# A change to a kernel

A Trainium2 kernel in Tile for eight cores. Each change is traced through the code before it is run; then its result is given, and at the end why.

## The inputs

From the reference program:

~~~python
kernel_name = 'mk_xattn_ffn_d1_seqx_r2_0ca223'
~~~

The reference program's inputs, by name, type and shape, before any split over the cores:

~~~text
x: bfloat16 [4, 1024, 1024]
ctx_1024: bfloat16 [4, 1024, 512]
L0_xattn_in_proj_w: bfloat16 [1024, 512]
L0_xattn_conv_w: bfloat16 [1024, 4]
L0_xattn_conv_b: bfloat16 [1024]
L0_xattn_x_proj_w: bfloat16 [64, 1024]
L0_xattn_dt_proj_w: bfloat16 [1024, 32]
L0_xattn_dt_proj_b: bfloat16 [1024]
L0_xattn_A_log: bfloat16 [1024, 16]
L0_xattn_D: bfloat16 [1024]
L0_ffn_W_base: bfloat16 [1024, 1024]
L0_ffn_b_base: bfloat16 [1024]
L0_ffn_W_router: bfloat16 [8, 1024]
L0_ffn_A_w: bfloat16 [8, 8, 1024]
L0_ffn_B_w: bfloat16 [8, 1024, 8]
~~~

## The kernel

This version passes the check below.

~~~python
from contextlib import ExitStack
from concourse import mybir, bass
from concourse.libnrt import PhysicalAddress, get_dma_mask_from_physical, logical_to_physical_core_id
AF = mybir.ActivationFunctionType
ALU = mybir.AluOpType
ET = mybir.EngineType
bf = mybir.dt.bfloat16
f32 = mybir.dt.float32
CHUNKS = [512, 256, 256]
STARTS = [0, 512, 768]
L = 1024
P = 128
def input_shard_spec():
    b = ("core_a", "core_b")
    return {
        "x": (b, None, None),
        "ctx_1024": (b, None, None),
        "L0_xattn_in_proj_w": ("hbm", None),
        "L0_xattn_conv_w": ("hbm", None),
        "L0_xattn_conv_b": ("hbm",),
        "L0_xattn_x_proj_w": (None, "hbm"),
        "L0_xattn_dt_proj_w": ("hbm", None),
        "L0_xattn_dt_proj_b": ("hbm",),
        "L0_xattn_A_log": ("hbm", None),
        "L0_xattn_D": ("hbm",),
    }
def kernel(tc, ins, outs):
    with ExitStack() as ctx:
        _body(ctx, tc, ins, outs)
def _body(ctx, tc, ins, outs):
    nc = tc.nc
    out = outs[0]
    x = ins["x"]
    NCH = len(CHUNKS)
    TM = max(CHUNKS)
    pid = nc.sync.partition_id()
    pid2 = nc.partition_id(engines={ET.SP, ET.Pool})
    hs = nc.sync.snap(pid % 2)
    hn = nc.sync.snap(1 - hs)
    hp_ = nc.tensor.snap(nc.tensor.partition_id() % 2)
    cst = ctx.enter_context(tc.sbuf_pool(name="cst", bufs=1))
    pa = ctx.enter_context(tc.sbuf_pool(name="pa", bufs=4))
    ph = ctx.enter_context(tc.sbuf_pool(name="ph", bufs=6))
    pc = ctx.enter_context(tc.sbuf_pool(name="pc", bufs=1))
    pw = ctx.enter_context(tc.sbuf_pool(name="pw", bufs=1))
    p2 = ctx.enter_context(tc.sbuf_pool(name="p2", bufs=2))
    psd = ctx.enter_context(tc.psum_pool(name="psd", bufs=2))
    psy = ctx.enter_context(tc.psum_pool(name="psy", bufs=2))
    psm = ctx.enter_context(tc.psum_pool(name="psm", bufs=2))
    def mm(out, lhsT, rhs, start, stop):
        nc.tensor.matmul(out, lhsT=lhsT, rhs=rhs, start=start, stop=stop, skip_group_check=True)
    wz = ph.tile([P, 512], bf, name="wz", tag="h")
    nc.vector.memset(wz[:], 0.0)
    wact = cst.tile([P, 2], f32, name="wact")
    nc.vector.memset(wact[:], 0.0)
    def pe_warm(n):
        wp = psm.tile([P, 512], f32, name="wp", tag="m")
        for _ in range(n):
            mm(wp[:], wz[:, 0:P], wz[:], True, True)
    def act_table(func):
        nc.scalar.activation(out=wact[:, 1:2], in_=wact[:, 0:1], func=func)
    ident = cst.tile([P, P], bf, name="ident")
    nc.gpsimd.memset(ident[:], 1.0)
    nc.gpsimd.affine_select(out=ident[:], in_=ident[:], pattern=[[1, P]], compare_op=ALU.is_equal,
                            fill=0.0, base=0, channel_multiplier=-1)
    ones = cst.tile([P, P], bf, name="ones")
    nc.vector.memset(ones[:], 1.0 / 1024.0)
    mhalf = cst.tile([P, 1], f32, name="mhalf")
    nc.vector.memset(mhalf[:], -0.5)
    al16 = cst.tile([P, 4, 16], bf, name="al16")
    nc.scalar.dma_start(out=al16[:], in_=ins["L0_xattn_A_log"][:, :].rearrange("(j p) n -> p j n", p=P))
    ipn = ph.tile([P, 4, 512], bf, name="ipn", tag="h")
    nc.sync.dma_start(out=ipn[:], in_=ins["L0_xattn_in_proj_w"][:, :].rearrange("(j p) d -> p j d", p=P))
    ctxn = [ph.tile([P, 4, 512], bf, name=f"ctxn{g}", tag="h") for g in range(2)]
    def ctx_load(g, n=1):
        nc.sync.dma_start(out=ctxn[g // 2][:, (g % 2) * 2:(g % 2) * 2 + 2 * n, :],
                          in_=ins["ctx_1024"][0, g * 256:(g + n) * 256, :].rearrange("(j p) d -> p j d", p=P))
    ctx_load(0)
    cw16 = cst.tile([P, 4, 4], bf, name="cw16")
    nc.sync.dma_start(out=cw16[:], in_=ins["L0_xattn_conv_w"][:, :].rearrange("(j p) k -> p j k", p=P))
    ctx_load(1)
    cb16 = cst.tile([P, 4], bf, name="cb16")
    nc.sync.dma_start(out=cb16[:], in_=ins["L0_xattn_conv_b"][:].rearrange("(j p) -> p j", p=P))
    xpn = p2.tile([64, 512], bf, name="xpn", tag="ot")
    nc.sync.dma_start(out=xpn[:], in_=ins["L0_xattn_x_proj_w"][:, :])
    dtn = cst.tile([P, 4, 32], bf, name="dtn")
    nc.sync.dma_start(out=dtn[:], in_=ins["L0_xattn_dt_proj_w"][:, :].rearrange("(j p) r -> p j r", p=P))
    db16 = cst.tile([P, 4], bf, name="db16")
    nc.sync.dma_start(out=db16[:], in_=ins["L0_xattn_dt_proj_b"][:].rearrange("(j p) -> p j", p=P))
    D16 = cst.tile([P, 4], bf, name="D16")
    nc.sync.dma_start(out=D16[:], in_=ins["L0_xattn_D"][:].rearrange("(j p) -> p j", p=P))
    ctx_load(2, 2)
    sz = cst.tile([P, 4, L], bf, name="sz")
    for j in range(4):
        nc.sync.dma_start(out=sz[:, j, :], in_=x[0, bass.ds(hs * 512 + j * P, P), :])
    ZR = P * 2048
    ZMAP = [0, 0, 0, 0, 0, 1, 2, 3]
    zer = ph.tile([P, 2048], bf, name="zer", tag="h")
    nc.gpsimd.memset(zer[:], 0.0)
    zreg = [nc.dram_tensor(f"zt{i}", [ZR + 2048], bf) for i in range(4)]
    zts = [zreg[k] for k in ZMAP]
    cds = nc.dram_tensor("cds", [16, L], bf)
    def zfill(i):
        nc.sync.dma_start(out=zreg[i][0:ZR].rearrange("(p f) -> p f", p=P), in_=zer[:])
    xnat = cst.tile([P, 4, 1024], bf, name="xnat")
    blk = 0
    blkof = {}
    for c in range(NCH):
        nb = CHUNKS[c] // 256
        for k in range(nb):
            blkof[(c, k)] = blk
            blk += 1
    def xnat_load(c, k):
        r0 = STARTS[c] + k * 128
        rows = bass.ds(hs * (CHUNKS[c] // 2) + r0, 128)
        b = blkof[(c, k)]
        nc.sync.dma_start(out=xnat[:, b, 0:512], in_=x[0, rows, bass.ds(hs * 512, 512)])
        nc.sync.dma_start(out=xnat[:, b, 512:1024], in_=x[0, rows, bass.ds(hn * 512, 512)])
    cbf = cst.tile([P, 4], f32, name="cbf")
    dbf = cst.tile([P, 4], f32, name="dbf")
    def casts():
        nc.vector.tensor_copy(out=cbf[:], in_=cb16[:])
        nc.vector.tensor_copy(out=dbf[:], in_=db16[:])
    Af = cst.tile([P, 4, 16], f32, name="Af")
    def a_prep():
        nc.scalar.activation(out=Af[:], in_=al16[:], func=AF.Exp)
        nc.vector.tensor_scalar(out=Af[:], in0=Af[:], scalar1=-1.0, scalar2=None, op0=ALU.mult)
    def evac(eng, out, in_):
        if eng == "A":
            nc.scalar.activation(out=out, in_=in_, func=AF.Copy)
        else:
            nc.vector.tensor_copy(out=out, in_=in_)
    cdg = cst.tile([P, 16, P], bf, name="cdg")
    nc.gpsimd.affine_select(out=cdg[:], in_=cw16[:].rearrange("p j k -> p (j k)").unsqueeze(2).to_broadcast([P, 16, P]),
                            pattern=[[0, 16], [1, P]], compare_op=ALU.is_equal, fill=0.0, base=0, channel_multiplier=-1)
    Ddg = cst.tile([P, 4, P], bf, name="Ddg")
    nc.gpsimd.affine_select(out=Ddg[:], in_=D16[:].unsqueeze(2).to_broadcast([P, 4, P]),
                            pattern=[[0, 4], [1, P]], compare_op=ALU.is_equal, fill=0.0, base=0, channel_multiplier=-1)
    ipT = cst.tile([P, 4, 512], bf, name="ipT")
    def ip_tr():
        pt = psd.tile([P, 4, 512], bf, name="pti", tag="db")
        for dk in range(4):
            for j in range(4):
                nc.tensor.transpose(pt[:, dk, j * P:(j + 1) * P], ipn[:, j, dk * P:(dk + 1) * P], ident[:])
        evac("D", ipT[:, 0:2, :], pt[:, 0:2, :])
        evac("A", ipT[:, 2:4, :], pt[:, 2:4, :])
    ctxT = pw.tile([P, 4, L], bf, name="ctxT", tag="wt")
    def ctx_tr(g, e0, e1):
        for d2 in range(2):
            pt = psm.tile([P, 2, 2, P], bf, name="pt2", tag="m")
            for d in range(2):
                dk = d2 * 2 + d
                for j in range(2):
                    nc.tensor.transpose(pt[:, d, j, :], ctxn[g // 2][:, (g % 2) * 2 + j, dk * P:(dk + 1) * P], ident[:])
            evac(e1 if d2 else e0, ctxT[:, d2 * 2:d2 * 2 + 2, g * 256:(g + 1) * 256], pt[:].rearrange("p d j t -> p d (j t)"))
    xpT = cst.tile([P, 4, 64], bf, name="xpT")
    dtT = cst.tile([32, 512], bf, name="dtT")
    def small_tr():
        pt = psm.tile([P, 4, 64], bf, name="pt3", tag="m")
        for j in range(4):
            nc.tensor.transpose(pt[:, j, :], xpn[:, j * P:(j + 1) * P], ident[0:64, 0:64])
        evac("D", xpT[:], pt[:])
        pt = psm.tile([32, 512], bf, name="pt4", tag="m")
        for j in range(4):
            nc.tensor.transpose(pt[:, j * P:(j + 1) * P], dtn[:, j, :], ident[:])
        evac("D", dtT[:], pt[:])
    zst = cst.tile([P, 4, 2, 6], f32, name="zst")
    zmv = cst.tile([P, 4, 2], f32, name="zmv")
    zrs = cst.tile([P, 4], f32, name="zrs")
    znb = cst.tile([P, 4], f32, name="znb")
    def z_stats(js):
        for j in js:
            for k in range(2):
                nc.vector.bn_stats(out=zst[:, j, k, :], in_=sz[:, j, k * 512:(k + 1) * 512])
            nc.vector.bn_aggr(out=zmv[:, j, :], in_=zst[:, j, :, :])
    def z_fin():
        nc.vector.tensor_scalar(out=zrs[:], in0=zmv[:, :, 1], scalar1=1e-5, scalar2=None, op0=ALU.add)
        nc.gpsimd.tensor_tensor(out=zrs[:], in0=zrs[:], in1=mhalf[:, 0:1].to_broadcast([P, 4]), op=ALU.pow)
    def z_fin2():
        nc.vector.scalar_tensor_tensor(out=znb[:], in0=zmv[:, :, 0], scalar=-1.0, in1=zrs[:], op0=ALU.mult, op1=ALU.mult)
    def z_silu(js):
        for j in js:
            nc.scalar.activation(out=sz[:, j, :], in_=sz[:, j, :], func=AF.Silu, scale=zrs[:, j:j + 1], bias=znb[:, j:j + 1])
    xdr = cst.tile([64, L], bf, name="xdr")
    ya = [cst.tile([P, 4, CHUNKS[c] // 2], bf, name=f"ya{c}") for c in range(NCH)]
    gat = nc.dram_tensor("gat", [4, L, 1024], bf)
    WTH = {}
    def wt_alloc():
        WTH["w"] = WT = pw.tile([P, 8, 1097], bf, name="WT", tag="wt")
        nc.gpsimd.memset(WT[:, :, 1096:1097], -1.0 / 1024.0)
    Bw = cst.tile([66, 1024], bf, name="Bw")
    CSb = cst.tile([P, 72], f32, name="CSb")
    nsend = 2 * sum(c // 256 for c in CHUNKS)
    cc = ctx.enter_context(tc.collective(
        replica_groups=[list(range(8))],
        shared_outs=[xdr[:], gat[:, :, :]] + [t[:] for t in ya], sems=3 + 2 * NCH + 2))
    sem_x = cc.sems[0:3]
    sem_y = cc.sems[3:3 + NCH]
    sem_o = cc.sems[3 + NCH:]
    def dest(arm, peer):
        me = arm.logical % 8
        dphys = logical_to_physical_core_id(arm.logical - me + peer, arm.node_id_4 & 1, trn_type="TRN2")
        dpa = PhysicalAddress.from_phys(dphys)
        return dict(pid=dpa.pnc, routing_id=dpa.rid, dma_engine_mask=get_dma_mask_from_physical(arm.pa.phys, dphys))
    S = [dict() for _ in range(NCH)]
    u = cst.tile([P, 4, L], bf, name="u")
    dl = cst.tile([P, 4, L], bf, name="dl")
    xT = cst.tile([P, 8, 512], bf, name="xT")
    XI, XD, DU, DG = {}, {}, {}, {}
    def fe_alloc(g):
        XI[g] = xin = ph.tile([P, 4, 515], bf, name="xin", tag="h")
        if g == 0:
            nc.gpsimd.memset(xin[:, :, 0:3], 0.0)
        else:
            nc.gpsimd.tensor_copy(out=xin[:, :, 0:3], in_=halo[:])
    HL = cst.tile([P, 4, 16], bf, name="HL")
    halo = cst.tile([P, 4, 3], bf, name="halo")
    def fe_in(g, o, N, ets, engs):
        c0 = g * 512
        for et in ets:
            pi = psm.tile([P, N], f32, name="pi", tag="m")
            for dk in range(4):
                mm(pi[:], ipT[:, dk, et * P:(et + 1) * P], ctxT[:, dk, c0 + o:c0 + o + N], dk == 0, dk == 3)
            evac(engs[et % 2], XI[g][:, et, 3 + o:3 + o + N], pi[:])
    def fe_in0(hf, pool, tag, engs):
        o = hf * 256
        tiles = [pool.tile([P, 2, 256], f32, name="pi0", tag=tag) for _ in range(2)]
        for q in range(2):
            for e in range(2):
                et = q * 2 + e
                for dk in range(4):
                    mm(tiles[q][:, e, :], ipT[:, dk, et * P:(et + 1) * P], ctxT[:, dk, o:o + 256], dk == 0 and e == 0, False)
            evac(engs[q], XI[0][:, q * 2:q * 2 + 2, 3 + o:259 + o], tiles[q][:])
    def fe_conv0(hf, pool, tag):
        o = hf * 256
        tiles = [pool.tile([P, 2, 256], f32, name="pv0", tag=tag) for _ in range(2)]
        for et in range(4):
            pv = tiles[et // 2]
            for k in range(4):
                mm(pv[:, et % 2, :], cdg[:, et * 4 + k, :], XI[0][:, et, o + k:o + k + 256], k == 0 and et % 2 == 0, False)
        for et in range(4):
            nc.scalar.activation(out=u[:, et, o:o + 256], in_=tiles[et // 2][:, et % 2, :], func=AF.Silu, bias=cbf[:, et:et + 1])
    def fe_dt0(hf, pool, tag):
        o = hf * 256
        tiles = [pool.tile([P, 2, 256], f32, name="pd0", tag=tag) for _ in range(2)]
        for et in range(4):
            pd = tiles[et // 2][:, et % 2, :]
            mm(pd, dtT[:, et * P:(et + 1) * P], XD[0][0:32, o:o + 256], et % 2 == 0, False)
            mm(pd, dtT[:, et * P:(et + 1) * P], xdr[0:32, o:o + 256], False, False)
        for et in range(4):
            nc.scalar.activation(out=dl[:, et, o:o + 256], in_=tiles[et // 2][:, et % 2, :], func=AF.Softplus, bias=dbf[:, et:et + 1])
    def fe_halo():
        nc.gpsimd.tensor_copy(out=halo[:], in_=XI[0][:, :, 512:515])
    def fe_conv(g, o, N, ets):
        c0 = g * 512 + o
        for et in ets:
            pv = psm.tile([P, N], f32, name="pv", tag="m")
            for k in range(4):
                mm(pv[:], cdg[:, et * 4 + k, :], XI[g][:, et, o + k:o + k + N], k == 0, k == 3)
            nc.scalar.activation(out=u[:, et, c0:c0 + N], in_=pv[:], func=AF.Silu, bias=cbf[:, et:et + 1])
    def fe_xd(g, o, N):
        c0 = g * 512 + o
        px = psm.tile([64, N], f32, name="px", tag="m")
        for et in range(4):
            mm(px[:], xpT[:, et, :], u[:, et, c0:c0 + N], et == 0, et == 3)
        if g not in XD:
            XD[g] = p2.tile([64, 512], bf, name="xd", tag="xd", bufs=1)
        evac("D" if g == 0 else "A", XD[g][:, o:o + N], px[:])
    def fe_send(g, o, N, si):
        c0 = g * 512 + o
        for arm in tc.SwitchCoreId([ET.Pool], n=256):
            me = arm.logical % 8
            cc.remote_dma(xdr[:, c0:c0 + N], XD[g][:, o:o + N], remote_sem=sem_x[si], **dest(arm, me ^ 1))
    def fe_recv(g, o, N, si):
        c0 = g * 512 + o
        cc.wait_inc(sem_x[si], 16, acquire=[xdr[:, c0:c0 + N]])
    def fe_bsum(g):
        c0 = g * 512
        XD["bc"] = bc = p2.tile([64, 512], bf, name="bc", tag="bc", bufs=1)
        nc.vector.tensor_tensor(out=bc[32:64, :], in0=XD[g][32:64, :], in1=xdr[32:64, c0:c0 + 512], op=ALU.add)
    def fe_cst(g):
        c0 = g * 512
        nc.sync.dma_start(out=cds[:, c0:c0 + 512], in_=XD["bc"][48:64, :])
    def fe_c(cs):
        for c in cs:
            T, cc0 = CHUNKS[c], STARTS[c]
            S[c]["Cb"] = Cb = pc.tile([P, 16, T], bf, name="Cb", tag=["Cb0", "Cb1", "Cb0"][c])
            q = 2048 // T
            for n in range(0, 16, q):
                nc.sync.dma_start(out=Cb[:, n:n + q, :], in_=cds[n:n + q, cc0:cc0 + T].unsqueeze(0).to_broadcast([P, q, T]))
    def fe_bdma(js):
        bc = XD["bc"]
        for j in js:
            dst = zts[j][0:P * 2049].rearrange("(p f) -> p f", f=2049)[:, 0:2048].rearrange("p (n t) -> n p t", t=P)[:, :, 0]
            nc.sync.dma_start(out=dst, in_=bc[32:48, (j % 4) * P:(j % 4 + 1) * P])
    def fe_bload(js):
        for j in js:
            DG[j] = dg = pc.tile([P, 2048], bf, name="dg", tag=f"dg{j % 6}")
            nc.sync.dma_start(out=dg[:], in_=zts[j][0:ZR].rearrange("(p f) -> p f", p=P))
    def fe_bt(hf):
        pb = psm.tile([P, 2, 64], f32, name="pb", tag="m")
        for j in range(2):
            o = (hf * 2 + j) * P
            mm(pb[:, j, :], XD[0][:, o:o + P], ident[0:64, 0:64], j == 0, False)
            mm(pb[:, j, :], xdr[:, o:o + P], ident[0:64, 0:64], False, True)
        XD["BT", hf] = BT = p2.tile([P, 2, 16], bf, name="BT", tag="BT")
        nc.vector.tensor_copy(out=BT[:], in_=pb[:, :, 32:48])
        for j in range(2):
            DG[hf * 2 + j] = pc.tile([P, 2048], bf, name="dg", tag=f"dg{hf * 2 + j}")
    def fe_bsel(hf, n, w):
        BT = XD["BT", hf]
        for j in range(2):
            nc.gpsimd.affine_select(out=DG[hf * 2 + j][:, n * P:(n + w) * P].rearrange("p (n t) -> p n t", t=P),
                                    in_=BT[:, j, n:n + w].unsqueeze(2).to_broadcast([P, w, P]),
                                    pattern=[[0, w], [1, P]], compare_op=ALU.is_equal, fill=0.0, base=0, channel_multiplier=-1)
    def fe_dt(g, o, N):
        c0 = g * 512 + o
        for et in range(4):
            pd = psm.tile([P, N], f32, name="pd", tag="m")
            mm(pd[:], dtT[:, et * P:(et + 1) * P], XD[g][0:32, o:o + N], True, False)
            mm(pd[:], dtT[:, et * P:(et + 1) * P], xdr[0:32, c0:c0 + N], False, True)
            nc.scalar.activation(out=dl[:, et, c0:c0 + N], in_=pd[:], func=AF.Softplus, bias=dbf[:, et:et + 1])
    def fe_du(g, o, N):
        c0 = g * 512 + o
        if g not in DU:
            DU[g] = ph.tile([P, 4, 512], bf, name="du", tag="h")
        for et in range(4):
            nc.vector.tensor_tensor(out=DU[g][:, et, o:o + N], in0=dl[:, et, c0:c0 + N], in1=u[:, et, c0:c0 + N], op=ALU.mult)
    def fe_xT(g, j0, eng):
        pt = psm.tile([P, 2, 512], bf, name="ptx", tag="m")
        for j in range(2):
            for et in range(4):
                nc.tensor.transpose(pt[:, j, et * P:(et + 1) * P], DU[g][:, et, (j0 + j) * P:(j0 + j + 1) * P], ident[:])
        evac(eng, xT[:, g * 4 + j0:g * 4 + j0 + 2, :], pt[:])
    def fe_ac(c):
        if c > 0:
            c0 = STARTS[c]
            S[c]["ac"] = ac = p2.tile([P, 4, 16], f32, name="ac", tag="ac")
            nc.vector.tensor_tensor(out=ac[:], in0=Af[:], in1=dl[:, :, c0:c0 + 1].to_broadcast([P, 4, 16]), op=ALU.mult)
            nc.scalar.activation(out=ac[:], in_=ac[:], func=AF.Exp)
    def sc_alloc(c):
        S[c]["yg"] = pw.tile([P, 2, 4, CHUNKS[c] // 2], bf, name="yg", tag=f"yg{c}")
    PIECES = []
    for c in range(NCH):
        nn = 2048 // CHUNKS[c]
        for et in range(4):
            for n0 in range(0, 16, nn):
                PIECES.append((c, et, n0, nn))
    NP = len(PIECES)
    AT, HT, HP, PY = {}, {}, {}, {}
    def p_clear(i):
        if i >= NP:
            return
        c, et, n0, nn = PIECES[i]
        AT[i] = pa.tile([P, nn, CHUNKS[c]], f32, name="a", tag="a")
        nc.gpsimd.memset(AT[i][:, :, 0:1], 0.0)
    def p_exp(i):
        if i >= NP:
            return
        c, et, n0, nn = PIECES[i]
        T = CHUNKS[c]
        for n in range(nn):
            nc.scalar.activation(out=AT[i][:, n, 1:T], in_=dl[:, et, STARTS[c] + 1:STARTS[c] + T], func=AF.Exp, scale=Af[:, et, n0 + n:n0 + n + 1])
    def hp_tile(c, et):
        if (c, et) not in HP:
            HP[(c, et)] = p2.tile([P, 16], bf, name="hp", tag="hp", bufs=6)
        return HP[(c, et)]
    def p_carry(i):
        c, et, n0, nn = PIECES[i]
        if c == NCH - 1:
            return
        T = CHUNKS[c]
        if i >= HL_FROM:
            hp = hp_tile(c + 1, et)
            nc.vector.tensor_tensor(out=hp[:, n0:n0 + nn].unsqueeze(2), in0=S[c + 1]["ac"][:, et, n0:n0 + nn].unsqueeze(2),
                                    in1=HT[i][:, :, T - 1:T], op=ALU.mult)
        else:
            nc.vector.tensor_copy(out=HL[:, et, n0:n0 + nn].unsqueeze(2), in_=HT[i][:, :, T - 1:T])
    def p_late_carry():
        for et in range((HL_FROM + 3) // 4):
            n1 = min(16, (HL_FROM - et * 4) * 4)
            hp = hp_tile(1, et)
            nc.vector.tensor_tensor(out=hp[:, 0:n1], in0=S[1]["ac"][:, et, 0:n1], in1=HL[:, et, 0:n1], op=ALU.mult)
    def p_scan(i, hf):
        c, et, n0, nn = PIECES[i]
        T = CHUNKS[c]
        nb, hn_, per = T // P, nn // 2, 512 // T
        if hf == 0:
            HT[i] = ph.tile([P, nn, T], bf, name="h", tag="h")
        db = psd.tile([P, hn_, T], f32, name="db", tag="db")
        for b in range(2):
            nA = n0 + hf * hn_ + b * per
            for j in range(nb):
                mm(db[:, b * per:(b + 1) * per, j * P:(j + 1) * P], xT[:, STARTS[c] // P + j, et * P:(et + 1) * P],
                   DG[STARTS[c] // P + j][:, nA * P:(nA + per) * P], j == 0, False)
            if c > 0:
                mm(db[:, b * per:(b + 1) * per, 0:1], ident[:], HP[(c, et)][:, nA:nA + per].unsqueeze(2), False, True)
        nc.vector.tensor_tensor_scan(
            out=HT[i][:, hf * hn_:(hf + 1) * hn_, :].rearrange("p n t -> p (n t)"),
            data0=AT[i][:, hf * hn_:(hf + 1) * hn_, :].rearrange("p n t -> p (n t)"),
            data1=db[:].rearrange("p n t -> p (n t)"), initial=0.0, op0=ALU.mult, op1=ALU.add)
    def p_mul(i):
        c, et, n0, nn = PIECES[i]
        T = CHUNKS[c]
        h = HT[i]
        eng = nc.vector if i in DVE_MUL else nc.gpsimd
        eng.tensor_tensor(out=h[:], in0=h[:], in1=S[c]["Cb"][:, n0:n0 + nn, :], op=ALU.mult)
    def p_sum(i):
        if not 0 <= i < NP:
            return
        c, et, n0, nn = PIECES[i]
        T = CHUNKS[c]
        if n0 == 0:
            PY[(c, et)] = py = psy.tile([P, T], f32, name="py", tag="y")
            mm(py[:], Ddg[:, et, :], u[:, et, STARTS[c]:STARTS[c] + T], True, False)
        py = PY[(c, et)]
        for n in range(nn):
            mm(py[:], ident[:], HT[i][:, n, :], False, n0 + n == 15)
    def p_gate(i):
        if not 0 <= i < NP:
            return
        c, et, n0, nn = PIECES[i]
        T, c0 = CHUNKS[c], STARTS[c]
        if n0 + nn == 16:
            nc.vector.tensor_tensor(out=S[c]["yg"][:, :, et, :], in0=PY[(c, et)][:].rearrange("p (a t) -> p a t", a=2),
                                    in1=sz[:, et, c0:c0 + T].rearrange("p (a t) -> p a t", a=2), op=ALU.mult)
    def ysl(c, i, t0, t1):
        if i < 4:
            return S[c]["yg"][:, bass.ds(hp_, 1), i, t0:t1].rearrange("p a t -> p (a t)")
        return ya[c][:, i - 4, t0:t1]
    def y_send(c):
        yg = S[c]["yg"]
        for arm in tc.SwitchCoreId([ET.Pool], n=256):
            me = arm.logical % 8
            cc.remote_dma(ya[c][:], yg[:, 1 - me % 2, :, :], remote_sem=sem_y[c], **dest(arm, me ^ 1))
    WS = {}
    def w_load(half):
        hv0 = hs if half == 0 else hn
        WS[half] = wn = pc.tile([P, 4, 1024], bf, name="wn", tag="Cb1")
        for j2 in range(2):
            r = bass.ds(hv0 * 512 + j2 * 256, 256)
            for q, hv in ((0, hs), (1, hn)):
                nc.sync.dma_start(out=wn[:, j2 * 2:j2 * 2 + 2, q * 512:(q + 1) * 512],
                                  in_=ins["L0_ffn_W_base"][r, bass.ds(hv * 512, 512)].rearrange("(j p) d -> p j d", p=P))
    def w_tr(jp):
        WT = WTH["w"]
        wn = WS[jp // 2]
        j0 = (jp % 2) * 2
        for k2 in range(2):
            pt = psm.tile([P, 4, 256], bf, name="ptw", tag="m")
            for k in range(4):
                for j in range(2):
                    nc.tensor.transpose(pt[:, k, j * P:(j + 1) * P], wn[:, j0 + j, (k2 * 4 + k) * P:(k2 * 4 + k + 1) * P], ident[:])
            evac("A", WT[:, k2 * 4:k2 * 4 + 4, jp * 256:(jp + 1) * 256], pt[:])
    def wr_load():
        WS["ran"] = ran = pc.tile([72, 1024], bf, name="ran", tag="dg4")
        for q, hv in ((0, hs), (1, hn)):
            nc.sync.dma_start(out=ran[0:8, q * 512:(q + 1) * 512], in_=ins["L0_ffn_W_router"][:, bass.ds(hv * 512, 512)])
            nc.sync.dma_start(out=ran[8:72, q * 512:(q + 1) * 512],
                              in_=ins["L0_ffn_A_w"][:, :, bass.ds(hv * 512, 512)].rearrange("e r d -> (e r) d"))
        WS["bwn"] = bwn = pc.tile([P, 8, 8, 8], bf, name="bwn", tag="dg5")
        for e in range(8):
            for q, hv in ((0, hs), (1, hn)):
                nc.sync.dma_start(out=bwn[:, q * 4:(q + 1) * 4, e, :],
                                  in_=ins["L0_ffn_B_w"][e, bass.ds(hv * 512, 512), :].rearrange("(j p) r -> p j r", p=P))
        for q, hv in ((0, hs), (1, hn)):
            nc.sync.dma_start(out=Bw[64:65, q * 512:(q + 1) * 512], in_=ins["L0_ffn_b_base"][bass.ds(hv * 512, 512)].unsqueeze(0))
    def wr_tr():
        WT = WTH["w"]
        ran, bwn = WS["ran"], WS["bwn"]
        pt = psm.tile([P, 8, 72], bf, name="ptr", tag="m")
        for k in range(8):
            nc.tensor.transpose(pt[:, k, :], ran[:, k * P:(k + 1) * P], ident[0:72, 0:72])
        evac("A", WT[:, :, 1024:1096], pt[:])
        pt = psm.tile([64, 8, P], bf, name="ptb", tag="m")
        for ob in range(8):
            nc.tensor.transpose(pt[:, ob, :], bwn[:, ob, :, :].rearrange("p e r -> p (e r)"), ident[:])
        nc.scalar.activation(out=Bw[0:64, :], in_=pt[:].rearrange("p a b -> p (a b)"), func=AF.Copy, scale=2.0)
    def w_cs():
        WT = WTH["w"]
        cs = p2.tile([1, 1024], bf, name="cs", tag="ot")
        for g in range(2):
            pcs = psm.tile([P, 512], f32, name="pcs", tag="m")
            for k in range(8):
                mm(pcs[:], ones[:], WT[:, k, g * 512:(g + 1) * 512], k == 0, k == 7)
            nc.scalar.activation(out=cs[:, g * 512:(g + 1) * 512], in_=pcs[0:1, :], func=AF.Copy, scale=1024.0)
        nc.sync.dma_start(out=Bw[65:66, :], in_=cs[:])
        pcs = psm.tile([P, 72], f32, name="pcs2", tag="m")
        for k in range(8):
            mm(pcs[:], ones[:], WT[:, k, 1024:1096], k == 0, k == 7)
        nc.scalar.activation(out=CSb[:], in_=pcs[:], func=AF.Copy, scale=1024.0)
    F = {}
    def ffn_x2(c, k, sqe="A"):
        b = blkof[(c, k)]
        f = F[(c, k)] = {}
        if k == 0:
            cc.wait_inc(sem_y[c], 16, acquire=[ya[c][:]])
        f["x2"] = x2 = p2.tile([P, 8, P], bf, name="x2", tag="x2", bufs=1)
        f["sq"] = sq = p2.tile([P, 8, P], bf, name="sq", tag="sq", bufs=1)
        for g in range(2):
            pp = psm.tile([P, 4, P], f32, name="pp", tag="m")
            for i in range(4):
                mm(pp[:, i, :], xnat[:, b, (g * 4 + i) * P:(g * 4 + i + 1) * P], ident[:], i == 0, False)
            for i in range(4):
                mm(pp[:, i, :], ident[:], ysl(c, g * 4 + i, k * P, (k + 1) * P), False, i == 3)
            evac("A", x2[:, g * 4:(g + 1) * 4, :], pp[:])
            if sqe == "A":
                nc.scalar.activation(out=sq[:, g * 4:(g + 1) * 4, :], in_=pp[:], func=AF.Square)
            else:
                nc.vector.tensor_tensor(out=sq[:, g * 4:(g + 1) * 4, :], in0=x2[:, g * 4:(g + 1) * 4, :], in1=x2[:, g * 4:(g + 1) * 4, :], op=ALU.mult)
    def ffn_pr(c, k):
        WT = WTH["w"]
        f = F[(c, k)]
        x2, sq = f["x2"], f["sq"]
        pr = psm.tile([P, 74], f32, name="pr", tag="m")
        for i in range(8):
            mm(pr[:, 0:73], x2[:, i, :], WT[:, i, 1024:1097], i == 0, False)
        for i in range(8):
            mm(pr[:, 73:74], sq[:, i, :], ones[:, 0:1], False, i == 7)
        ra = p2.tile([P, 74], f32, name="ra", tag="ra")
        nc.vector.tensor_copy(out=ra[:], in_=pr[:])
        nm = ra[:, 72:73]
        va = p2.tile([P, 2], f32, name="va", tag="va")
        nc.vector.scalar_tensor_tensor(out=va[:, 0:1], in0=nm, scalar=nm, in1=ra[:, 73:74], op0=ALU.mult, op1=ALU.subtract)
        nc.vector.tensor_scalar(out=va[:, 0:1], in0=va[:, 0:1], scalar1=0.0, scalar2=-1.0, op0=ALU.min, op1=ALU.mult)
        nc.vector.tensor_scalar(out=va[:, 0:1], in0=va[:, 0:1], scalar1=1e-5, scalar2=None, op0=ALU.add)
        lc = p2.tile([P, 72], f32, name="lc", tag="lc")
        nc.vector.scalar_tensor_tensor(out=lc[:], in0=CSb[:], scalar=nm, in1=ra[:, 0:72], op0=ALU.mult, op1=ALU.add)
        m8 = p2.tile([P, 8], f32, name="m8", tag="m8")
        nc.vector.max(out=m8[:], in_=lc[:, 0:8])
        gw = p2.tile([P, 8], f32, name="gw", tag="gw")
        nc.vector.tensor_scalar(out=gw[:], in0=lc[:, 0:8], scalar1=m8[:, 0:1], scalar2=None, op0=ALU.subtract)
        f["gw"], f["m8"], f["lc"], f["rs"], f["nm"], f["va"] = gw, m8, lc, va[:, 1:2], nm, va
    def ffn_rs(c, k):
        f = F[(c, k)]
        nc.gpsimd.tensor_tensor(out=f["rs"], in0=f["va"][:, 0:1], in1=mhalf[:], op=ALU.pow)
    def ffn_exp(c, k):
        f = F[(c, k)]
        nc.scalar.activation(out=f["gw"][:], in_=f["gw"][:], func=AF.Exp, scale=f["rs"])
    def ffn_g(c, k, g):
        WT = WTH["w"]
        f = F[(c, k)]
        if g == 0:
            f["t1"] = p2.tile([P, 1024], bf, name="t1", tag="t1", bufs=1)
        po = psm.tile([P, 512], f32, name="po", tag="m")
        for i in range(8):
            mm(po[:], f["x2"][:, i, :], WT[:, i, g * 512:(g + 1) * 512], i == 0, i == 7)
        nc.scalar.activation(out=f["t1"][:, g * 512:(g + 1) * 512], in_=po[:], func=AF.Copy, scale=f["rs"])
    def ffn_gate(c, k):
        f = F[(c, k)]
        gw, m8, lc, rs, nm = f["gw"], f["m8"], f["lc"], f["rs"], f["nm"]
        gs = p2.tile([P, 1], f32, name="gs", tag="gs")
        nc.vector.scalar_tensor_tensor(out=gw[:], in0=lc[:, 0:8], scalar=m8[:, 1:2], in1=gw[:], op0=ALU.is_ge, op1=ALU.mult, accum_out=gs[:])
        nc.vector.reciprocal(out=gs[:], in_=gs[:])
        nc.vector.tensor_tensor(out=gs[:], in0=gs[:], in1=rs, op=ALU.mult)
        f["hg"] = hg = p2.tile([P, 66], bf, name="hg", tag="hg")
        nc.vector.memset(hg[:, 64:65], 1.0)
        nc.vector.tensor_tensor(out=hg[:, 65:66], in0=nm, in1=rs, op=ALU.mult)
        nc.vector.scalar_tensor_tensor(out=hg[:, 0:64].rearrange("p (e r) -> p e r", r=8), in0=lc[:, 8:72].rearrange("p (e r) -> p e r", r=8),
                                       scalar=gs[:, 0:1], in1=gw[:].unsqueeze(2).to_broadcast([P, 8, 8]), op0=ALU.mult, op1=ALU.mult)
    def ffn_aug(c, k):
        f = F[(c, k)]
        pg = psm.tile([66, P], bf, name="pg", tag="m")
        nc.tensor.transpose(pg[:], f["hg"][:], ident[:])
        f["aug"] = aug = p2.tile([66, P], bf, name="aug", tag="aug")
        evac("A", aug[:], pg[:])
    def ffn_out(c, k, eng, halves=(0, 1)):
        f = F[(c, k)]
        b = blkof[(c, k)]
        if 0 in halves:
            f["ot"] = p2.tile([P, 1024], bf, name="ot", tag="ot")
        ot = f["ot"]
        for g in halves:
            po = psm.tile([P, 512], f32, name="po2", tag="m")
            mm(po[:], ident[:], xnat[:, b, g * 512:(g + 1) * 512], True, False)
            for i in range(4):
                mm(po[:, i * P:(i + 1) * P], ysl(c, g * 4 + i, k * P, (k + 1) * P), ident[:], False, False)
            if eng == "A":
                mm(po[:], ident[:], f["t1"][:, g * 512:(g + 1) * 512], False, False)
            mm(po[:], f["aug"][:], Bw[:, g * 512:(g + 1) * 512], False, True)
            if eng == "A":
                evac("A", ot[:, g * 512:(g + 1) * 512], po[:])
            else:
                nc.vector.tensor_tensor(out=ot[:, g * 512:(g + 1) * 512], in0=po[:], in1=f["t1"][:, g * 512:(g + 1) * 512], op=ALU.add)
    def ffn_tail(c, k):
        WT = WTH["w"]
        b = blkof[(c, k)]
        ffn_pr(c, k)
        f = F[(c, k)]
        ffn_rs(c, k)
        pog = psd.tile([P, 2, 512], f32, name="pog", tag="db")
        por = psd.tile([P, 2, 512], f32, name="por", tag="db")
        for g in range(2):
            mm(por[:, g, :], ident[:], xnat[:, b, g * 512:(g + 1) * 512], True, False)
            for i in range(4):
                mm(por[:, g, i * P:(i + 1) * P], ysl(c, g * 4 + i, k * P, (k + 1) * P), ident[:], False, False)
        for i in range(8):
            mm(pog[:, 0, :], f["x2"][:, i, :], WT[:, i, 0:512], i == 0, i == 7)
        for i in range(4):
            mm(pog[:, 1, :], f["x2"][:, i, :], WT[:, i, 512:1024], i == 0, False)
        ffn_exp(c, k)
        ffn_gate(c, k)
        ffn_aug(c, k)
        for g in range(2):
            mm(por[:, g, :], f["aug"][:], Bw[:, g * 512:(g + 1) * 512], False, True)
        for i in range(4, 8):
            mm(pog[:, 1, :], f["x2"][:, i, :], WT[:, i, 512:1024], False, i == 7)
        t1 = p2.tile([P, 1024], bf, name="t1", tag="t1", bufs=1)
        f["ot"] = ot = p2.tile([P, 1024], bf, name="ot", tag="ot")
        for g in range(2):
            nc.scalar.activation(out=t1[:, g * 512:(g + 1) * 512], in_=pog[:, g, :], func=AF.Copy, scale=f["rs"])
            nc.vector.tensor_tensor(out=ot[:, g * 512:(g + 1) * 512], in0=por[:, g, :], in1=t1[:, g * 512:(g + 1) * 512], op=ALU.add)
            o_send(c, k, [g], 3 + g)
    def o_send(c, k, halves=(0, 1), si=None):
        Tt = CHUNKS[c] // 2
        for arm in tc.SwitchCoreId([ET.Pool], n=256):
            me = arm.logical % 8
            bb, hh = me // 2, me % 2
            r0 = STARTS[c] + hh * Tt + k * P
            for q in halves:
                col = (q ^ hh) * 512
                cc.remote_dma(gat[bb, r0:r0 + P, col:col + 512], F[(c, k)]["ot"][:, q * 512:(q + 1) * 512],
                              remote_sem=sem_o[blkof[(c, k)] if si is None else si], **dest(arm, 0))
    def store(c, k):
        Tt, c0 = CHUNKS[c] // 2, STARTS[c]
        with tc.If(pid2 == 0):
            ge = gat[:, c0:c0 + 2 * Tt, :].rearrange("b (h t) d -> b h t d", h=2)[:, :, k * P:(k + 1) * P, :]
            oe = out[:, c0:c0 + 2 * Tt, :].rearrange("b (h t) d -> b h t d", h=2)[:, :, k * P:(k + 1) * P, :]
            cc.wait_inc(sem_o[blkof[(c, k)]], 2 * (4 * 16 + 4 * 8), acquire=[gat[:, c0 + h * Tt + k * P:c0 + h * Tt + (k + 1) * P, :] for h in range(2)])
            for h in range(2):
                nc.sync.dma_start(out=oe[:, h], in_=ge[:, h])
    def store_half(c, g, si):
        Tt, c0 = CHUNKS[c] // 2, STARTS[c]
        with tc.If(pid2 == 0):
            r = [(slice(c0 + h * Tt, c0 + (h + 1) * Tt), slice((g ^ h) * 512, (g ^ h) * 512 + 512)) for h in range(2)]
            cc.wait_inc(sem_o[si], 4 * 16 + 4 * 8, acquire=[gat[:, a, b] for a, b in r])
            for a, b in r:
                nc.sync.dma_start(out=out[:, a, b], in_=gat[:, a, b])
    DVE_MUL = {NP - 1}
    LAG = 3
    def ffn_steps(hk, s0, c, k):
        for d, fs in [(0, [lambda: ffn_x2(c, k)]),
                      (1, [lambda: ffn_pr(c, k), lambda: ffn_rs(c, k)]),
                      (2, [lambda: ffn_g(c, k, 0), lambda: ffn_exp(c, k)]),
                      (3, [lambda: ffn_g(c, k, 1), lambda: ffn_gate(c, k)]),
                      (4, [lambda: ffn_aug(c, k)]),
                      (5, [lambda: ffn_out(c, k, "A")]),
                      (6, [lambda: o_send(c, k)])]:
            hk.setdefault(s0 + d, []).extend(fs)
    AD = "AD"
    HL_FROM = 13
    hooks = {
        0: [lambda: fe_alloc(1), lambda: fe_in(1, 0, 512, [0], "AA"), lambda: zfill(0), lambda: zfill(1), lambda: z_fin()],
        1: [lambda: fe_in(1, 0, 512, [1], "AA"), lambda: zfill(2), lambda: zfill(3), lambda: w_load(0), lambda: z_fin2()],
        2: [lambda: fe_in(1, 0, 512, [2], "AA")],
        3: [lambda: fe_in(1, 0, 512, [3], "AA"), lambda: wt_alloc(), lambda: xnat_load(0, 0)],
        4: [lambda: fe_conv(1, 0, 512, [0, 1, 2, 3]), lambda: z_silu([0, 1, 2, 3]), lambda: fe_xd(1, 0, 512)],
        5: [lambda: fe_send(1, 0, 512, 2), lambda: wr_load(), lambda: xnat_load(0, 1)],
        6: [lambda: w_tr(0)],
        7: [lambda: fe_recv(1, 0, 512, 2), lambda: w_tr(1), lambda: fe_bsum(1), lambda: fe_bdma([4, 5, 6, 7]), lambda: fe_cst(1)],
        8: [lambda: w_load(1)],
        9: [lambda: fe_dt(1, 0, 512)],
        10: [lambda: fe_du(1, 0, 512)],
        11: [lambda: fe_xT(1, 0, "A"), lambda: fe_xT(1, 2, "A"), lambda: fe_ac(1), lambda: fe_ac(2)],
        12: [lambda: w_tr(2), lambda: p_late_carry()],
        13: [lambda: w_tr(3)],
        14: [lambda: wr_tr(), lambda: fe_bload([4, 5]), lambda: fe_c([1])],
        16: [lambda: w_cs()],
        15: [lambda: sc_alloc(1)],
        18: [lambda: y_send(0), lambda: fe_bload([6, 7]), lambda: fe_c([2])],
        19: [lambda: xnat_load(1, 0), lambda: xnat_load(2, 0)],
        23: [lambda: sc_alloc(2)],
        26: [lambda: y_send(1)],
    }
    ffn_steps(hooks, 19, 0, 0)
    ffn_steps(hooks, 22, 0, 1)
    ffn_steps(hooks, 27, 1, 0)
    hooks.setdefault(28, []).append(lambda: store(0, 0))
    hooks.setdefault(31, []).append(lambda: store(0, 1))
    with tc.manual_schedule(engines={ET.Activation, ET.Pool, ET.DVE, ET.PE, ET.SP}):
        act_table(AF.Exp)
        pe_warm(8)
        a_prep()
        act_table(AF.Silu)
        ip_tr()
        casts()
        ctx_tr(0, "D", "A")
        fe_alloc(0)
        fe_in0(0, psd, "db", "DA")
        ctx_tr(1, "D", "A")
        fe_in0(1, psd, "db", "DA")
        fe_conv0(0, psy, "y")
        z_stats([0, 1])
        small_tr()
        z_stats([2])
        fe_conv0(1, psd, "db")
        fe_xd(0, 0, 256)
        fe_send(0, 0, 256, 0)
        fe_halo()
        act_table(AF.Softplus)
        fe_xd(0, 256, 256)
        fe_send(0, 256, 256, 1)
        for i in range(4):
            p_clear(i)
        ctx_tr(2, "D", "D")
        fe_recv(0, 0, 256, 0)
        fe_bt(0)
        fe_dt0(0, psy, "y")
        fe_recv(0, 256, 256, 1)
        fe_bt(1)
        fe_dt0(1, psd, "db")
        fe_bsel(0, 0, 8)
        fe_bsel(1, 0, 8)
        fe_bsel(0, 8, 8)
        fe_bsel(1, 8, 8)
        fe_du(0, 0, 256)
        ctx_tr(3, "D", "D")
        fe_xT(0, 0, "D")
        fe_du(0, 256, 256)
        fe_bsum(0)
        fe_xT(0, 2, "D")
        z_stats([3])
        fe_cst(0)
        fe_c([0])
        sc_alloc(0)
        p_exp(0)
        p_exp(1)
        p_exp(2)
        for i in range(NP + LAG):
            if i < NP:
                if i > 0:
                    p_clear(i + 3)
                p_scan(i, 0)
            p_sum(i - LAG)
            if i < NP:
                p_scan(i, 1)
                p_carry(i)
                p_mul(i)
            p_gate(i - LAG)
            for hk in hooks.get(i, []):
                hk()
            p_exp(i + 3)
        y_send(2)
        pe_warm(6)
        store(1, 0)
        ffn_x2(2, 0, "D")
        pe_warm(3)
        ffn_tail(2, 0)
        store_half(2, 0, 3)
        store_half(2, 1, 4)
~~~

## The check

Each version is built for the chip and then run in the instruction-level simulator with its race detector on. The run must end, and the outputs must be finite and agree with the reference within bounds. A version can fail by a data race, a semaphore race, a deadlock, NaN or inf, wrong values, a read of memory that it has not written, or a refusal by the build. The simulator fills memory that was never written with NaN and refuses most reads of bytes that still belong to an earlier tile. Tile gives a tile its slot at its first write; tiles of one tag take their slots in the order in which the code first writes them, while other ready work may be reordered; a deadlock over slots is found when the kernel is built.

## Change 1, to the kernel above

~~~diff
--- before.py
+++ after.py
@@ -138,12 +138,11 @@
                             pattern=[[0, 4], [1, P]], compare_op=ALU.is_equal, fill=0.0, base=0, channel_multiplier=-1)
     ipT = cst.tile([P, 4, 512], bf, name="ipT")
     def ip_tr():
-        pt = psd.tile([P, 4, 512], bf, name="pti", tag="db")
+        pts = [psm.tile([P, 512], bf, name="pti", tag="m") for _ in range(2)] + [psy.tile([P, 512], bf, name="pti", tag="y") for _ in range(2)]
         for dk in range(4):
             for j in range(4):
-                nc.tensor.transpose(pt[:, dk, j * P:(j + 1) * P], ipn[:, j, dk * P:(dk + 1) * P], ident[:])
-        evac("D", ipT[:, 0:2, :], pt[:, 0:2, :])
-        evac("A", ipT[:, 2:4, :], pt[:, 2:4, :])
+                nc.tensor.transpose(pts[dk][:, j * P:(j + 1) * P], ipn[:, j, dk * P:(dk + 1) * P], ident[:])
+            evac("A" if dk % 2 else "D", ipT[:, dk, :], pts[dk][:])
     ctxT = pw.tile([P, 4, L], bf, name="ctxT", tag="wt")
     def ctx_tr(g, e0, e1):
         for d2 in range(2):
@@ -405,6 +404,12 @@
         h = HT[i]
         eng = nc.vector if i in DVE_MUL else nc.gpsimd
         eng.tensor_tensor(out=h[:], in0=h[:], in1=S[c]["Cb"][:, n0:n0 + nn, :], op=ALU.mult)
+    def p_mulh(i, hf):
+        c, et, n0, nn = PIECES[i]
+        q = nn // 2
+        h = HT[i]
+        nc.vector.tensor_tensor(out=h[:, hf * q:(hf + 1) * q, :], in0=h[:, hf * q:(hf + 1) * q, :],
+                                in1=S[c]["Cb"][:, n0 + hf * q:n0 + (hf + 1) * q, :], op=ALU.mult)
     def p_sum(i):
         if not 0 <= i < NP:
             return
@@ -585,28 +590,50 @@
     def ffn_tail(c, k):
         WT = WTH["w"]
         b = blkof[(c, k)]
-        ffn_pr(c, k)
-        f = F[(c, k)]
-        ffn_rs(c, k)
+        f = F[(c, k)] = {}
+        cc.wait_inc(sem_y[c], 16, acquire=[ya[c][:]])
+        f["x2"] = x2 = p2.tile([P, 8, P], bf, name="x2", tag="x2", bufs=1)
+        f["sq"] = sq = p2.tile([P, 8, P], bf, name="sq", tag="sq", bufs=1)
+        por = psd.tile([P, 2, 512], f32, name="por", tag="db")
         pog = psd.tile([P, 2, 512], f32, name="pog", tag="db")
-        por = psd.tile([P, 2, 512], f32, name="por", tag="db")
+        pp = [psm.tile([P, 4, P], f32, name="pp", tag="m") for _ in range(2)]
+        def pp_y(g):
+            for i in range(4):
+                mm(pp[g][:, i, :], ident[:], ysl(c, g * 4 + i, k * P, (k + 1) * P), False, i == 3)
+        def por_y(g):
+            for i in range(4):
+                mm(por[:, g, i * P:(i + 1) * P], ysl(c, g * 4 + i, k * P, (k + 1) * P), ident[:], False, False)
+        for g in range(2):
+            for i in range(4):
+                mm(pp[g][:, i, :], xnat[:, b, (g * 4 + i) * P:(g * 4 + i + 1) * P], ident[:], i == 0, False)
+            if g == 0:
+                pp_y(0)
         for g in range(2):
             mm(por[:, g, :], ident[:], xnat[:, b, g * 512:(g + 1) * 512], True, False)
-            for i in range(4):
-                mm(por[:, g, i * P:(i + 1) * P], ysl(c, g * 4 + i, k * P, (k + 1) * P), ident[:], False, False)
-        for i in range(8):
-            mm(pog[:, 0, :], f["x2"][:, i, :], WT[:, i, 0:512], i == 0, i == 7)
+        por_y(0)
+        evac("A", x2[:, 0:4, :], pp[0][:])
+        nc.vector.tensor_tensor(out=sq[:, 0:4, :], in0=x2[:, 0:4, :], in1=x2[:, 0:4, :], op=ALU.mult)
         for i in range(4):
-            mm(pog[:, 1, :], f["x2"][:, i, :], WT[:, i, 512:1024], i == 0, False)
+            mm(pog[:, 0, :], x2[:, i, :], WT[:, i, 0:512], i == 0, False)
+        pp_y(1)
+        nc.vector.tensor_copy(out=x2[:, 4:8, :], in_=pp[1][:])
+        nc.scalar.activation(out=sq[:, 4:8, :], in_=pp[1][:], func=AF.Square)
+        por_y(1)
+        ffn_pr(c, k)
+        ffn_rs(c, k)
+        for i in range(4, 8):
+            mm(pog[:, 0, :], x2[:, i, :], WT[:, i, 0:512], False, i == 7)
+        for i in range(4):
+            mm(pog[:, 1, :], x2[:, i, :], WT[:, i, 512:1024], i == 0, False)
         ffn_exp(c, k)
         ffn_gate(c, k)
+        t1 = p2.tile([P, 1024], bf, name="t1", tag="t1", bufs=1)
+        f["ot"] = ot = p2.tile([P, 1024], bf, name="ot", tag="ot")
         ffn_aug(c, k)
         for g in range(2):
             mm(por[:, g, :], f["aug"][:], Bw[:, g * 512:(g + 1) * 512], False, True)
         for i in range(4, 8):
-            mm(pog[:, 1, :], f["x2"][:, i, :], WT[:, i, 512:1024], False, i == 7)
-        t1 = p2.tile([P, 1024], bf, name="t1", tag="t1", bufs=1)
-        f["ot"] = ot = p2.tile([P, 1024], bf, name="ot", tag="ot")
+            mm(pog[:, 1, :], x2[:, i, :], WT[:, i, 512:1024], False, i == 7)
         for g in range(2):
             nc.scalar.activation(out=t1[:, g * 512:(g + 1) * 512], in_=pog[:, g, :], func=AF.Copy, scale=f["rs"])
             nc.vector.tensor_tensor(out=ot[:, g * 512:(g + 1) * 512], in0=por[:, g, :], in1=t1[:, g * 512:(g + 1) * 512], op=ALU.add)
@@ -636,7 +663,7 @@
             cc.wait_inc(sem_o[si], 4 * 16 + 4 * 8, acquire=[gat[:, a, b] for a, b in r])
             for a, b in r:
                 nc.sync.dma_start(out=out[:, a, b], in_=gat[:, a, b])
-    DVE_MUL = {NP - 1}
+    DVE_MUL = set()
     LAG = 3
     def ffn_steps(hk, s0, c, k):
         for d, fs in [(0, [lambda: ffn_x2(c, k)]),
@@ -650,7 +677,7 @@
     AD = "AD"
     HL_FROM = 13
     hooks = {
-        0: [lambda: fe_alloc(1), lambda: fe_in(1, 0, 512, [0], "AA"), lambda: zfill(0), lambda: zfill(1), lambda: z_fin()],
+        0: [lambda: ctx_tr(2, "D", "A"), lambda: ctx_tr(3, "D", "A"), lambda: fe_alloc(1), lambda: fe_in(1, 0, 512, [0], "AA"), lambda: zfill(0), lambda: zfill(1), lambda: z_fin()],
         1: [lambda: fe_in(1, 0, 512, [1], "AA"), lambda: zfill(2), lambda: zfill(3), lambda: w_load(0), lambda: z_fin2()],
         2: [lambda: fe_in(1, 0, 512, [2], "AA")],
         3: [lambda: fe_in(1, 0, 512, [3], "AA"), lambda: wt_alloc(), lambda: xnat_load(0, 0)],
@@ -702,19 +729,17 @@
         fe_send(0, 256, 256, 1)
         for i in range(4):
             p_clear(i)
-        ctx_tr(2, "D", "D")
         fe_recv(0, 0, 256, 0)
+        fe_dt0(0, psy, "y")
         fe_bt(0)
-        fe_dt0(0, psy, "y")
         fe_recv(0, 256, 256, 1)
+        fe_dt0(1, psd, "db")
         fe_bt(1)
-        fe_dt0(1, psd, "db")
         fe_bsel(0, 0, 8)
         fe_bsel(1, 0, 8)
         fe_bsel(0, 8, 8)
         fe_bsel(1, 8, 8)
         fe_du(0, 0, 256)
-        ctx_tr(3, "D", "D")
         fe_xT(0, 0, "D")
         fe_du(0, 256, 256)
         fe_bsum(0)
@@ -731,20 +756,22 @@
                 if i > 0:
                     p_clear(i + 3)
                 p_scan(i, 0)
+            if 0 < i < NP:
+                p_carry(i - 1)
+                p_mul(i - 1)
+            if i == NP - 1:
+                p_mulh(i, 0)
             p_sum(i - LAG)
             if i < NP:
                 p_scan(i, 1)
-                p_carry(i)
-                p_mul(i)
+            if i == NP - 1:
+                p_mulh(i, 1)
             p_gate(i - LAG)
             for hk in hooks.get(i, []):
                 hk()
             p_exp(i + 3)
         y_send(2)
-        pe_warm(6)
         store(1, 0)
-        ffn_x2(2, 0, "D")
-        pe_warm(3)
         ffn_tail(2, 0)
         store_half(2, 0, 3)
         store_half(2, 1, 4)
~~~

### Trace

1. The diff, hunk by hunk.
- `ip_tr`: one two-bank `psd` tile becomes four `[P, 512]` bf16 tiles, two in `psm` tag "m" and two in `psy` tag "y", each with its own evacuation.
- New `p_mulh(i, hf)`: VectorE multiply of half of `HT[i]` by `Cb`.
- `ffn_tail`: takes in the `sem_y` wait and x2/sq work, with new matmul orders on `pp`, `por`, `pog`.
- `DVE_MUL` becomes empty.
- Hook 0 gains `ctx_tr(2)` and `ctx_tr(3)`, which leave the prologue; `fe_dt0` moves before `fe_bt`.
- The loop: `p_carry` and `p_mul` now run for `i - 1`, after `p_scan(i, 0)`; the last piece uses `p_mulh`.
- The tail loses two `pe_warm` calls and `ffn_x2(2, 0, "D")`.

2. `ip_tr`. Does it overflow PSUM or write a wrong block? A row is 512 bf16 = 1 KiB, inside one 2 KiB bank. Banks: psd 2 x 2, psy 2, psm 2, eight in all. For dk 0..3, `ipT[:, dk, :]` receives `pts[dk]`, so all four blocks are filled. The pools have two slots per tag; the earlier "m" holder is the `pe_warm` tile, finished on PE. The transposes only overwrite. Closed by `evac(... ipT[:, dk, :], pts[dk][:])`.

3. `ctx_tr(2)` and `ctx_tr(3)` in hook 0. Does anything read `ctxT[:, :, 512:1024]` earlier? Only `fe_in(1, ...)` does, and in hook 0 it stands after both calls. Tag "h" has six slots, first written by wz, ipn, ctxn0, ctxn1, zer, xin0. DU0 and HT0 come next; wz's last reader is now the first `pe_warm` and ipn's is `ip_tr`, so both are free. xin1 can take ctxn0's slot and HT1 xin0's, after `fe_halo`. HT2 can take ctxn1's, whose last readers are in hook 0. No cycle appears. WT reuses ctxT's slot in hook 3, after the last `fe_in`.

4. `fe_dt0` before `fe_bt`. Both read `XD[0]` and `xdr` after the same `fe_recv` for that half: 0:256 after the first, 256:512 after the second. Order between the two readers does not matter.

5. The loop shift, slots and multiplies. PIECES: chunk 0 has nn = 4, 16 pieces (0..15); chunks 1 and 2 have nn = 8 and 8 pieces each (16..23, 24..31), so NP = 32. `p_sum(i - 3)` needs `p_mul(i - 3)`, now issued in trip i - 2: still earlier. HT tiles alive at trip i are i-3..i, four. Trip 31: `p_mul(30)`, then `p_mulh(31, 0)` after the first half scan and `p_mulh(31, 1)` after the second; halves 0:4 and 4:8 cover nn = 8. Piece 31 is in the last chunk, so no carry is owed. Chunk carries: piece 15's is made in trip 16, and `HP[(1, 3)]` is first read at piece 22; piece 23's is made in trip 24 and read at 31. These close.

6. The loop shift against the hooks. Does a hook read what `p_carry` of the same trip used to write? `p_late_carry` is in hook 12: `12: [lambda: w_tr(2), lambda: p_late_carry()]`. With `HL_FROM = 13`, `range((13 + 3) // 4)` is et 0..3. For et = 0, n1 = min(16, 52) = 16; et = 1, min(16, 36) = 16; et = 2, min(16, 20) = 16; et = 3, min(16, 4) = 4. So it reads `HL[:, 3, 0:4]`.
The writer is `p_carry(i)` for i < 13: `nc.vector.tensor_copy(out=HL[:, et, n0:n0 + nn]...)`. Piece 12 is c = 0, et = 3, n0 = 0, nn = 4, which is exactly that range. Piece 11 fills et = 2, n 12..15, in trip 12, still in time.

7. When does `p_carry(12)` run? The new line is `if 0 < i < NP: p_carry(i - 1)`, so piece 12 is carried in trip 13. Hook 12 runs at the end of trip 12. Both are VectorE work inside `tc.manual_schedule` with DVE listed, so the code's order stands: the read comes first. Could another writer supply those bytes? HL is a `cst` tile with bufs = 1; its only writer is `p_carry`, there is no memset, and each (et, n) column is written at most once. So 4 columns on 128 partitions are read before any write, on every schedule. In the old order `p_carry(12)` preceded hook 12.

8. Consequence. `HP[(1, 3)][:, 0:4]` takes the product of `ac` with never-written bytes, which the simulator holds as NaN. It would then enter the scan of piece 22 through `ident`. The later write of HL in trip 13 cannot mend HP.

9. `ffn_tail`, briefly. `por` and `pog` have two banks each in psd, first written in that order, with all scans issued before. `pp` takes both "m" slots; `pr` takes the first after evac and `pg` the second after the copy and Square. Each starting matmul per bank is first in its bank: `pp[g]` at i = 0, `por[:, g]` at the xnat matmul, `pog[:, 0]` and `pog[:, 1]` at i = 0. ScalarE and VectorE both read `pp[1]`, one bank; the Trainium skill says such reads collide if simultaneous, and the language's per-bank tracking serialises two engines within a tensor. sq halves are both written before `ffn_pr`. `ya[2]` is acquired by the wait at the top.

10. Weighing. No build refusal or slot cycle emerged. The certain fault is the read of `HL[:, 3, 0:4]` in hook 12, one trip before its only write. It is met in the middle of the run, before the reworked tail. The expected failure is a read of memory never written, with NaN as its visible content.

Verdict before the run: it reads memory that it has not written, or goes out of bounds (chance of passing: 4 in 100).

### Result

The version read memory that it had not written, or went out of bounds.

~~~text
concourse.bass_interp.WorkerFailure: Worker process crashed during simulation: 1 (exit code 1), 2 (exit code 1), 6 (exit code 1)
Worker 1 raised RuntimeError: Attempt to read data for sbuf tensor HL_196 (id: 46) accessed memory that's uninitialized
(The other workers' errors are in this exception's `raised`, and on stderr.)
~~~

## Trying a fix

Steps 6 and 7 found this: the message's `HL_196` is `HL`, and its uninitialized bytes are the four columns of piece 12. The repair puts `p_late_carry` after `p_carry(12)` and before trip 16; hook 13 does so and keeps the shifted loop.

~~~diff
--- before.py
+++ after.py
@@ -690,6 +690,6 @@
         10: [lambda: fe_du(1, 0, 512)],
         11: [lambda: fe_xT(1, 0, "A"), lambda: fe_xT(1, 2, "A"), lambda: fe_ac(1), lambda: fe_ac(2)],
-        12: [lambda: w_tr(2), lambda: p_late_carry()],
-        13: [lambda: w_tr(3)],
+        12: [lambda: w_tr(2)],
+        13: [lambda: w_tr(3), lambda: p_late_carry()],
         14: [lambda: wr_tr(), lambda: fe_bload([4, 5]), lambda: fe_c([1])],
         16: [lambda: w_cs()],
~~~

`p_carry(12)` runs early in trip 13, so hook 13 reads a complete `HL`. `ac` comes from hook 11, `p_carry(13)` writes other columns in trip 14, and `HP[(1, 0)]` is first read in trip 16. The six `hp` slots still suffice. The remaining risk is a second fault in the reworked tail or in the prologue's slots, which the crash would have hidden; a recount of banks and start flags shows none. Chance of passing: 91 in 100.

The patched version passed the check.

The pass confirms that the order is mended and that no second fault stops the run; the patched version was not run on a chip. The patch cures the fault and gives up no part of the change. By the code, setting `HL_FROM = 12` would serve too (not run), since `p_carry(12)` then writes `hp` directly, with `ac` from hook 11. The forecast counts a slot fault as hidden by the crash: a deadlock over slots "is found when the kernel is built", and that build had succeeded.

## Why change 1 failed

The rule that decides the case is that a read must follow a write of its bytes; it comes from the check. Before the change `p_carry(i)` stood in trip i ahead of the hooks, so a hook found the carry of its own trip's piece already made. By the code a chip would be harmed too: stale SBUF bytes would enter chunk 1's carry (not run).

The trace in hindsight. Steps 6 and 7 decided it, and both recount correctly. Step 5 named piece 15's carry in trip 16 and piece 23's in trip 24, both in time, and left the hook to step 6. Step 10 expected NaN as the visible content; the message reports the read itself refused and shows no NaN.

Step 3 names slots that xin1, HT1 and HT2 "can take"; their last readers are all earlier in the code, so those placements are possible, though the code does not fix which free slot a tile gets.

The pass of the patched version settles the doubts over slots and the tail for the simulator.

To carry over. When a loop is shifted so that a producer runs one trip later, check every hook keyed to a trip number that reads what the producer writes, at the last index that the hook needs.
